# A change to a kernel

A Trainium2 kernel in raw Bass. Each change is traced through the code before it is run; then its result is given, and at the end why.

## The inputs

From the reference program:

~~~python
kernel_name = 'mk_prb_d1_jaxref_r8_c470a9'
~~~

The reference program's inputs, by name, type and shape:

~~~text
L0_attn_x: float32 [16, 512, 128]
L0_attn_Wq: float32 [128, 1024]
L0_attn_Wk: float32 [128, 1024]
L0_attn_Wv: float32 [128, 1024]
L0_attn_Wo: float32 [1024, 128]
L0_attn_bo: float32 [128]
L0_attn_rel_pos_bias: float32 [16, 128]
L0_ffn_wqkv: float32 [2, 128, 1536]
L0_ffn_q_scale: float32 [2, 64]
L0_ffn_k_scale: float32 [2, 64]
L0_ffn_wo: float32 [2, 512, 128]
L0_ffn_ln_g: float32 [2, 128]
L0_ffn_ln_b: float32 [2, 128]
L0_ffn_w1: float32 [2, 128, 682]
L0_ffn_b1: float32 [2, 682]
L0_ffn_w2: float32 [2, 341, 128]
L0_ffn_b2: float32 [2, 128]
~~~

## The kernel

This version passes the check below. Parts that the changes do not touch are left out, as marked.

~~~python
import numpy as np
import concourse.bass as bass
from concourse import mybir
from contextlib import ExitStack
F32 = mybir.dt.float32
F32R = mybir.dt.float32r
ALU = mybir.AluOpType
ACT = mybir.ActivationFunctionType
AX = mybir.AxisListType
P = 128
B, T, D = 16, 512, 128
TT = T // P
NT = B * TT
H, DH = 16, 64
HP = H // 2
HD = H * DH
NREL = 128
EXT = 384
NEG = -1.0e30
LN_EPS = 1e-5
FH = 8
FI = FH * DH
FC = FI // P
WIN = 64
HID = 341
CH = [128, 128, 85]
DEPTH = 2
# ... lines 28 to 33 left out
def at(b, per, k):
    if isinstance(b, int):
        return max(per * b + k, 0)
    return b * per + k
def pair_slots(eng, slot, extra=0):
# ... lines 39 to 63 left out
def y_step(b, p, par):
    if p >= 4:
        return (b, p - 4, par) if has_scores(b) else None
    if isinstance(b, int) and b == 0:
        return None
# ... lines 69 to 75 stand in the diff
            return ctx.enter_context(nc.sbuf_tensor(name, shape, dt))
# ... lines 77 to 87 stand in the diff
        rstd = sb("rstd", [P, TT])
        mhalf = sb("mhalf", [P, TT])
        xb = sb("xb", [P, 2, TT, D])
        yacc = sb("yacc", [P, TT, D])
# ... lines 92 to 96 left out
        L = sb("L", [P, RING, 2, LSZ])
# ... lines 98 to 100 left out
        PT = sb("PT", [P, 5, T])
        o = sb("o", [P, 4, T])
        Lf = L[:].rearrange("p r h k -> p (r h k)")
        raw = Lf[:, 0:3 * HD]
# ... lines 105 to 108 left out
        ps_t, ps_o, ps_item = bank[4:6], bank[6], bank[7]
# ... lines 110 to 124 left out
        s_gate_dve = sem("gate_dve")
        s_gate_pool = sem("gate_pool")
# ... lines 127 to 130 left out
        s_st = sem("stats_done")
# ... lines 132 to 135 left out
        s_xf = sem("xf_kept")
# ... lines 137 to 139 left out
        s_k, s_kh, s_kl = sem("k_done"), sem("k_hi_out"), sem("k_lo_out")
        s_V, s_Ve = sem("v_done"), sem("v_out")
        s_S = [sem("scores_a_done"), sem("scores_b_done")]
        s_L = sem("logits_done")
        s_E = sem("exp_done")
        s_R = sem("rinv_done")
        s_N = sem("probs_done")
        s_T = sem("probsT_done")
        s_C = {"D": sem("probsT_out_dve"), "A": sem("probsT_out_act")}
        s_PV = [sem("pv_a_done"), sem("pv_b_done")]
        s_O = sem("heads_out")
        s_Y = sem("y_done")
        s_Ya = sem("y_added")
        s_out = [sem("stored_first"), sem("stored_second")]
        block = ctx.enter_context(nc.Block())
        xv = x.rearrange("b (t p) d -> p (b t) d", p=P)
        ov = out.rearrange("b (t p) d -> p (b t) d", p=P)
        def copy_fill(eng, copy, engine, tail, k, how=()):
# ... lines 158 to 164 left out
        def _(sp):
            def weight(n, W):
                sp.dma_start(raw[:, n * HD:n * HD + HD], W).then_inc(s_w[n], 16)
            def hankel_rows(n):
                sp.dma_start(hankel[:, 4 * n:4 * n + 4, :],
                             bass.AP(ext_dram.tensor, 4 * n * EXT, [[1, P], [EXT, 4], [1, 2 * P]])).then_inc(s_hank[n], 16)
            sp.dma_start(xb[:, 0], xv[:, 0:TT, :]).then_inc(s_x[0], 16)
            weight(0, Wq)
            sp.wait_ge(s_ext, 3)
            sp.dma_start(ext_dram, ext).then_inc(s_extd, 16)
            weight(1, Wk)
            sp.wait_ge(s_extd, 16)
            hankel_rows(0)
            weight(2, Wv)
            for n in range(1, 4):
                hankel_rows(n)
# ... lines 181 to 186 stand in the diff
                for half in range(2):
                    sp.wait_ge(s_Ya, at(b, HP, 7 + half))
                    sp.dma_start(ov[:, bass.ds(b * TT + 2 * half, 2), :],
                                 yacc[:, 2 * half:2 * half + 2, :]).then_inc(s_out[half], 16)
            for b in range(B):
# ... lines 192 to 197 stand in the diff
            nc.gpsimd.memset(flip, 0.0).then_inc(s_id0, 1)
            nc.gpsimd.memset(mhalf[:], -0.5).then_inc(s_mh, 1)
            pool.wait_ge(s_id0, 2)
            nc.gpsimd.affine_select(out=ident[:], in_=ident[:], compare_op=ALU.not_equal, fill=1.0, base=0,
                                    pattern=[[-1, P]], channel_multiplier=1).then_inc(s_id, 1)
# ... lines 203 to 228 left out
            def slot(b, p, par):
# ... lines 230 to 233 left out
                if before is not None:
# ... lines 235 to 237 left out
                    for a in range(2):
                        for i in range(TT):
                            t = L[:, h % RING, a, LOFF[i]:LOFF[i] + (i + 1) * P]
                            nc.gpsimd.tensor_scalar(t, t, rinv[:, h % RING, a, i:i + 1], 1.0, ALU.mult,
                                                    ALU.mult).then_inc(s_N, 1)
                if p == 2 and has_scores(b) and has_next(b):
# ... lines 244 to 249 stand in the diff
            act.dma_start(ext[:, P:P + NREL], rel).then_inc(s_rel, 16)
            act.dma_start(bo_b[:], bo.partition_broadcast(P)).then_inc(s_bo, 16)
            for n, hi in enumerate((wq_hi, wk_hi)):
                act.wait_ge(s_w[n], 16)
                nc.scalar.activation(hi[:], raw[:, n * HD:n * HD + HD], ACT.Copy).then_inc(s_whi[n], 1)
# ... lines 255 to 392 left out
                        copy_fill(dve, nc.vector.tensor_copy, "D", tail, k)
# ... lines 394 to 585 left out
def tile_slots(eng, slot, lag=TT + 1):
# ... lines 587 to 597 left out
def batch_slots(eng, slot, lag):
    for b in range(B + lag):
        slot(b, b % 2)
def batch_back(b, lag):
    if isinstance(b, int) and not 0 <= b - lag < B:
        return None
    return b - lag
def load_shifted(sp, hs, xf, b, t, s_hs):
    x_t = xf[:, bass.ds(b * TT + t, 1), :].squeeze(1)
    half = D // 2
    sp.dma_start(hs[:, t, 0:half], x_t[:, 0:half]).then_inc(s_hs, 16)
    sp.dma_start(hs[1:P, t, half:D], x_t[0:P - 1, half:D]).then_inc(s_hs, 16)
    if t > 0:
        x_p = xf[:, bass.ds(b * TT + t - 1, 1), :].squeeze(1)
        sp.dma_start(hs[0:1, t, half:D], x_p[P - 1:P, half:D]).then_inc(s_hs, 16)
def load_shifted_batch(sp, hs, xf, b, r, s_hs):
    x_b = xf[:, bass.ds(b * TT, TT), :]
    half = D // 2
    sp.dma_start(hs[:, r, :, 0:half], x_b[:, :, 0:half]).then_inc(s_hs, 16)
    sp.dma_start(hs[1:P, r, :, half:D], x_b[0:P - 1, :, half:D]).then_inc(s_hs, 16)
# ... lines 618 to 630 stand in the diff
    hT_hi, hT_lo, w_hi, w_lo = w["hT_hi"], w["hT_lo"], w["w_hi"], w["w_lo"]
    sq, ssq, rn = w["sq"], w["ssq"], w["rn"]
    ab, qkr, qT, kT, v, vm = w["ab"], w["qkr"], w["qT"], w["kT"], w["v"], w["vm"]
    L, rmax, nmax, rsum, rinv, PT, OT = (w[n] for n in ("L", "rmax", "nmax", "rsum", "rinv", "PT", "OT"))
    tab, mask, ident_r = w["tab"], w["mask"], w["ident_r"]
    block_ctx = nc.Block()
    block = block_ctx.__enter__()
# ... lines 638 to 657 stand in the diff
            if two is not None:
                vb, vt = two
                sp.wait_ge(sem["v_out"], at(vb, TT, vt + 1))
# ... lines 661 to 681 stand in the diff
            one, two, three = (tile_back(b, t, k) for k in range(1, 4))
            def rotate(k, tile):
                if tile is None:
                    return
                tb, tt = tile
                pool.wait_ge(sem[("q_products", "k_products")[k]], at(tb, TT, tt + 1))
                pool.wait_ge(sem[("qT_done", "kT_done")[k]], at(tb, TT, tt - 1))
                for s in range(2):
                    nc.gpsimd.tensor_tensor(halves(qkr[:, tt % 2, k], s), halves(ab[:, tt % 2, k, 0], s),
                                            halves(ab[:, tt % 2, k, 1], 1 - s), ALU.add).then_inc(
                                                sem[("q_rotated", "k_rotated")[k]], 1)
            rotate(1, two)
            rotate(0, one)
            if three is not None:
                tb, tt = three
                pool.wait_ge(sem["rinv_even"], at(tb, TT, tt + 1))
                a = L[:, tt % 2, 0]
                nc.gpsimd.tensor_tensor(a, a, rinv[:, tt % 2, 0].unsqueeze(2).to_broadcast([P, FC, P]),
                                        ALU.mult).then_inc(sem["probs_even"], 1)
            if one is not None:
                tb, tt = one
                r = tt % 2
                pool.wait_ge(sem["ssq"], at(tb, TT, tt + 1))
                for a in ("exp_even", "exp_odd"):
# ... lines 706 to 711 stand in the diff
        def slot(b, t):
            now, one, two, three, four = (tile_back(b, t, k) for k in range(5))
            def square(k):
                if now is None:
# ... lines 716 to 720 left out
            def exps(a, tile):
# ... lines 722 to 726 left out
                for k in range(FC):
                    nc.scalar.activation(L[:, ot % 2, a, k, :], ps_s[a][:, k * P:k * P + P], ACT.Exp,
                                         bias=nmax[:, ot % 2, a, k:k + 1], scale=rn[:, ot % 2, 2 * k + a:2 * k + a + 1],
                                         accum_out=rsum[:, ot % 2, a, k:k + 1]).then_inc(sem[("exp_even", "exp_odd")[a]], 1)
            def rotated_out(k):
                if two is None:
                    return
                ob, ot = two
# ... lines 735 to 741 stand in the diff
                if three is None:
                    return
                ob, ot = three
                act.wait_ge(sem["PT_done"], at(ob, 2 * TT, 2 * ot + a + 1))
                for n in ("pv_even", "pv_odd"):
                    act.wait_ge(sem[n], at(ob, TT, ot))
# ... lines 748 to 751 left out
                nc.scalar.activation(hT_hi[:, t % 2, :], ps_q[:, 0:P], ACT.Copy).then_inc(sem["hT_hi"], 1)
# ... lines 753 to 756 left out
            if four is not None:
                xb, xt = four
# ... lines 759 to 765 stand in the diff
                for a in ("pv_even", "pv_odd"):
                    act.wait_ge(sem[a], at(vb, TT, vt - 2))
                nc.scalar.activation(v[:, vt, :], ps_v[:], ACT.Copy).then_inc(sem["v_out"], 1)
            square(1)
            probs_out(0)
            probs_out(1)
            exps(0, two)
# ... lines 773 to 781 stand in the diff
            def inverse(a, tile):
                if tile is None:
                    return
                tb, tt = tile
                dve.wait_ge(sem[("exp_even", "exp_odd")[a]], at(tb, FC * TT, FC * tt + FC))
# ... lines 787 to 823 left out
                dve.wait_ge(sem["rn"], at(ib, TT, it - 1))
# ... lines 825 to 837 left out
                dve.wait_ge(sem["rn"], at(ob, TT, ot + 1))
# ... lines 839 to 848 left out
                nc.vector.tensor_tensor(a, ps_o[:, 0:D], a, ALU.add).then_inc(sem["x_out"], 1)
# ... lines 850 to 852 left out
                dve.wait_ge(sem["hT_hi"], at(b, TT, t + 1))
                nc.vector.tensor_tensor(hT_lo[:, t % 2, :], ps_q[:, 0:P], hT_hi[:, t % 2, :].bitcast(F32),
                                        ALU.subtract).then_inc(sem["hT_lo"], 1)
            if two is not None:
                ib, it = two
                dve.wait_ge(sem["rn"], at(ib, TT, it + 1))
                dve.wait_ge(sem["k_rotated"], at(ib, 2 * TT, 2 * it + 2))
                kr = qkr[:, it % 2, 1].rearrange("p (h e) -> p h e", h=FH)
                nc.vector.tensor_tensor(kr, kr, rn[:, it % 2, FH:2 * FH].unsqueeze(2).to_broadcast([P, FH, DH]),
# ... lines 862 to 867 stand in the diff
        pe.wait_ge(sem["w_lo"], 1)
        def slot(b, t):
# ... lines 870 to 879 stand in the diff
                ob, ot = tile
                if k == 0:
                    pe.wait_ge(sem["q_rotated"], at(ob, 2 * TT, 2 * ot + 2))
                else:
                    pe.wait_ge(sem["kr"], at(ob, TT, ot + 1))
                pe.wait_ge(sem[f"PT_out{k}"], at(ob, TT, ot - 1))
# ... lines 886 to 888 left out
            def scores():
                if three is None:
                    return
                ob, ot = three
                for a in range(2):
                    pe.wait_ge(sem[("exp_even", "exp_odd")[a]], at(ob, FC * TT, FC * ot))
                    nc.tensor.matmul(ps_s[a][:].rearrange("p (k j) -> p k j", k=FC), ident_r[:],
                                     mask[:, min(ot, 1), :].unsqueeze(1).to_broadcast([P, FC, P]), start=True, stop=False,
# ... lines 897 to 902 stand in the diff
                        for a in range(2):
                            r, q, o = slice(DH * a, DH * a + DH), slice(WIN * half, WIN * half + WIN), ot * P + WIN * half
                            last = nc.tensor.matmul(ps_s[a][q, k * P:k * P + P], qT[r, k, q], kT[r, k, o:o + P],
                                                    start=False, stop=(k == FC - 1), skip_group_check=True)
# ... lines 907 to 918 left out
            def values():
                if four is None:
                    return
                tb, tt = four
                pe.wait_ge(sem["v_out"], at(tb, TT, tt + 1))
                per = 32 if tt > 0 else 16
                pe.wait_ge(sem[f"vm{tt}"], at(tb, per, per))
                if five is not None:
                    pe.wait_ge(sem["x_out"], at(five[0], TT, five[1] + 1))
                for a in range(2):
                    pe.wait_ge(sem[f"PT_out{a}"], at(tb, TT, tt + 1))
                for k in range(FC):
                    for half in range(2):
                        for a in range(2):
                            head, q = slice((2 * k + a) * DH, (2 * k + a) * DH + DH), slice(WIN * half, WIN * half + WIN)
                            o = k * P + WIN * half
                            last = nc.tensor.matmul(ps_o[DH * a:DH * a + DH, o:o + WIN], (vm, v)[half][:, tt, head],
                                                    PT[:, a, k, q], start=True, stop=True)
                            if k == FC - 1 and half == 1:
                                last.then_inc(sem[("pv_even", "pv_odd")[a]], 1)
            if one is not None:
                ib, it = one
                pe.wait_ge(sem["hT_lo"], at(ib, TT, it + 1))
# ... lines 942 to 952 left out
                pe.wait_ge(sem["OT_out"], at(xb, TT, xt + 1))
                for k in range(FC):
                    last = nc.tensor.matmul(ps_o[:, 0:D], OT[:, k, :], c["wo4"][:, k, :], start=(k == 0), stop=(k == FC - 1))
# ... lines 956 to 969 left out
def gated_mlp(nc, c, d, l, w):
    xf, ident, bank, sem = c["xf"], c["ident"], c["bank"], w["mlp"]
    ps_g, ps_a, ps_t, ps_y = bank[0:3], bank[3:6], bank[6], bank[7]
    stats, mv, ve, rstd, hn, hT, hT_hi, hT_lo, G, Hh = (w[n] for n in (
        "stats", "mv", "ve", "rstd", "hn", "mT", "mT_hi", "mT_lo", "G", "Hh"))
    hs, w1_hi, w1_lo = w["hs2"], w["w1_hi"], w["w1_lo"]
    block_ctx = nc.Block()
# ... lines 977 to 1012 stand in the diff
        def slot(b, r):
            one, two = batch_back(b, 1), batch_back(b, 2)
            def gelu(j):
                if two is None:
                    return
                act.wait_ge(sem["ga_done"], at(two, 6, 2 * j + 1))
                act.wait_ge(sem["H"], at(two, 3, j - 2))
                n = CH[j]
                nc.scalar.activation(G[0:n, j, :], ps_g[j][0:n, :], ACT.Gelu, bias=c["b1"][0:n, 3 + j:4 + j]).then_inc(sem["gelu"], 1)
            gelu(0)
# ... lines 1023 to 1029 stand in the diff
            gelu(1)
            gelu(2)
# ... lines 1032 to 1047 stand in the diff
                n = CH[j]
                dve.wait_ge(sem["gelu"], at(two, 3, j + 1))
                dve.wait_ge(sem["ga_done"], at(two, 6, 2 * j + 2))
                if j == 0:
                    dve.wait_ge(sem["y_done"], at(two, 1, -1))
# ... lines 1053 to 1072 stand in the diff
        batch_slots(dve, slot, 3)
    @block.tensor
    def _(pe):
        def slot(b, r):
            one, two, three = (batch_back(b, k) for k in range(1, 4))
# ... lines 1078 to 1085 left out
                    nc.tensor.matmul(ps[0:n, :], w1_hi[:, col], hT_lo[:, r, :], start=False, stop=True).then_inc(sem["ga_done"], 1)
# ... lines 1087 to 1090 left out
                        last = nc.tensor.matmul(ps_y[:, t * D:t * D + D], Hh[0:n, 1 - r, j, t * P:t * P + P], c["w2"][0:n, j, :],
                                                start=(j == 0), stop=(j == 2))
                return last
            if two is not None:
                pe.wait_ge(sem["w_lo"], 1)
                pe.wait_ge(sem["hT_lo"], at(two, 1, 1))
                pe.wait_ge(sem["H"], at(two, 3, -2))
            hidden(0)
            if three is not None:
                pe.wait_ge(sem["H"], at(three, 3, 3))
                pe.wait_ge(sem["x_out"], at(three, 1, 0))
                second(range(2))
            if one is not None:
                pe.wait_ge(sem["hn"], at(one, TT, TT))
                pe.wait_ge(sem["hT_hi"], at(one, 1, 0))
                for t in range(TT):
                    last = nc.tensor.transpose(ps_t[:, t * P:t * P + P], hn[:, t, :], ident[:])
                last.then_inc(sem["T_done"], 1)
            if three is not None:
                second(range(2, TT)).then_inc(sem["y_done"], 1)
            if two is not None:
                pe.wait_ge(sem["H"], at(two, 3, 0))
            hidden(1)
            hidden(2)
        batch_slots(pe, slot, 3)
    block_ctx.__exit__(None, None, None)
ATTN_SEMS = ["hs0", "hs1", "hs2", "hs3", "weights", "tab", "w_hi", "w_lo", "hT_done", "hT_hi", "hT_lo", "q_done", "k_done", "v_done",
             "v_out", "q_squared", "k_squared", "ssum", "ssq", "rn", "q_products", "k_products", "q_rotated", "k_rotated", "kr", "qT_done", "qT_out", "kT_done",
# ... lines 1119 to 1227 stand in the diff
    inv_freq = f(1.0) / np.power(f(10000.0), half / f(DH))
    t = np.arange(T, dtype=f)
    ang = t[:, None] * inv_freq[None, :].astype(f)
    base = (half + f(0.4 * DH)) / f(1.4 * DH)
    power = (t - T // 2) / f(WIN // 2)
    scale = np.power(base[None, :], power[:, None])
    cos, sin = np.cos(ang), np.sin(ang)
    both = lambda a, b: np.concatenate([a, b], axis=1).astype(f)
# ... lines 1236 to 1238 left out
def program(nc, x, Wq, Wk, Wv, Wo, bo, rel, wqkv, q_scale, k_scale, wo, ln_g, ln_b, w1, b1, w2, b2, rope, out, ext_dram):
    with ExitStack() as ctx:
        c = {"xf": ctx.enter_context(nc.sbuf_tensor("xf", [P, NT, D], F32)),
             "ident": ctx.enter_context(nc.sbuf_tensor("ident", [P, P], F32)),
# ... lines 1243 to 1250 stand in the diff
def kernel(**inputs):
    import numpy as _np
# ... lines 1253 to 1261 left out
    rope = rope_constants()
    arrays["rope"] = rope
    args.append(nc.dram_tensor("rope", rope.shape, _mybir.dt.float32, kind="ExternalInput").ap())
# ... lines 1265 to 1269 left out
~~~

## The check

Each version is built for the chip and then run in the instruction-level simulator with its race detector on. The run must end, and the outputs must be finite and agree with the reference within bounds. A version can fail by a data race, a semaphore race, a deadlock, NaN or inf, wrong values, a read of memory that it has not written, or a refusal by the build. The simulator fills memory that was never written with NaN and refuses most reads of bytes that still belong to an earlier tile. The race detector takes semaphore waits and drains, with what follows from them, as order. Queue order serves between TensorE's matmuls and transposes, except in the row-tile case below; on another engine it does not order a compute instruction's write after an earlier compute instruction's read, whatever the distance. It also counts as data races, when nothing orders them, two engines on one PSUM bank and 32-partition quadrant, reads included; two matmuls from different row tiles of one tiling mode into one bank and quadrant; and two Pool instructions in which different Q7 cores both read or both write the same 16 partitions, the cores being counted from each operand's start partition. A wait on an engine's compute instruction covers its earlier compute instructions. Most reads of SBUF or PSUM bytes last written under another tensor's name are refused, padding included.

## Change 1, to the kernel above

~~~diff
--- before.py
+++ after.py
@@ -69,7 +69,7 @@
     return (b - 1, p + 4, 1 - par)
 def copies(b, p, engine, upto):
     return at(b, HP * COPIER.count(engine), COPIER.count(engine) * p + COPIER[:upto].count(engine))
-def causal_attention(nc, c, x, Wq, Wk, Wv, Wo, bo, rel, out, ext_dram):
+def causal_attention(nc, c, d, w, x, Wq, Wk, Wv, Wo, bo, rel, out, ext_dram):
     xf, ident, bank = c["xf"], c["ident"], c["bank"]
     with ExitStack() as ctx:
         def sb(name, shape, dt=F32):
@@ -77,11 +77,11 @@
         def sem(name):
             return ctx.enter_context(nc.semaphore(name))
         wq_hi, wq_lo = sb("wq_hi", [P, HD], F32R), sb("wq_lo", [P, HD], F32R)
-        wk_hi, wk_lo = sb("wk_hi", [P, HD], F32R), sb("wk_lo", [P, HD], F32R)
-        wv_hi, wv_lo = sb("wv_hi", [P, HD], F32R), sb("wv_lo", [P, HD], F32R)
+        wk_hi, wk_lo = c["wk_hi"], sb("wk_lo", [P, HD], F32R)
+        wv_hi, wv_lo = c["wv_hi"], c["wv_lo"]
         wo = sb("wo_pairs", [P, HP, D])
         bo_b = sb("bo_b", [P, D])
-        bias_tab = sb("bias_tab", [P, H, T])
+        bias_tab = w["rows"]
         stats = sb("stats", [P, TT, 6])
         mv = sb("mv", [P, TT, 2])
         ve = sb("ve", [P, TT])
@@ -181,6 +181,14 @@
             sp.dma_start(xb[:, 1], xv[:, TT:2 * TT, :]).then_inc(s_x[1], 16)
             sp.dma_start(wo[:], Wo.rearrange("(c p) n -> p c n", p=P)).then_inc(s_wo, 16)
             def turn(b, par):
+                if b == B - 1:
+                    sp.wait_ge(s_L, at(b, 8 * HP, 8 * 4))
+                    load_attention_weights(sp, c, d, w, 0, w["s_load"])
+                if b == 1:
+                    sp.wait_ge(s_xf, 1)
+                    sp.wait_ge(w["s_hs_zero"], 1)
+                    for t in range(TT):
+                        load_shifted(sp, c["hs"], xf, 0, t, w["attn"][f"hs{t}"])
                 if not isinstance(b, int) or b < B - 2:
                     sp.wait_ge(s_Ya, at(b, HP, 2))
                     sp.dma_start(xb[:, par], xv[:, bass.ds(b * TT + 2 * TT, TT), :]).then_inc(s_x[par], 16)
@@ -192,6 +200,9 @@
                 turn(b, b % 2)
             for half in range(2):
                 sp.wait_ge(s_out[half], 16 * B)
+            sp.wait_ge(w["s_load"], 16 * 5)
+            for t in range(TT):
+                sp.wait_ge(w["attn"][f"hs{t}"], shifted_count(t))
         @block.gpsimd
         def _(pool):
             nc.gpsimd.memset(ident[:], 0.0).then_inc(s_id0, 1)
@@ -244,6 +255,14 @@
                     scale_of(b + 1)
                 if p == 4 and has_scores(b) and has_next(b):
                     keep(b + 1, 1 - par)
+                if (b, p) == (0, 6):
+                    build_masks(nc, pool, c, w)
+                for n in {(B - 1, 6): (0, 1, 2), (B - 1, 7): (3, 4, 5), (B, 0): (6, 7)}.get((b, p), ()):
+                    if n == 4:
+                        pool.wait_ge(s_V, HP * B)
+                    if n == 6:
+                        pool.wait_ge(s_k, HP * B)
+                    prepare_attention(nc, pool, c, w, n, w["s_load"])
             pair_slots(pool, slot, 1)
         @block.scalar
         def _(act):
@@ -618,13 +637,74 @@
     sp.dma_start(hs[0:1, r, 1:TT, half:D], x_b[P - 1:P, 0:TT - 1, half:D]).then_inc(s_hs, 16)
 def shifted_count(t):
     return 48 if t > 0 else 32
-def load_attention_weights(eng, c, d, l, s):
+def load_attention_weights(eng, c, d, w, l, s):
     def row(a):
-        return a[bass.ds(l, 1), :].to_broadcast([P, DH])
-    eng.dma_start(c["wqkv"][:], d["wqkv"][bass.ds(l, 1), :, :].squeeze(0)).then_inc(s, 16)
-    eng.dma_start(c["wo4"][:], d["wo"][bass.ds(l, 1), :, :].squeeze(0).rearrange("(c p) n -> p c n", p=P)).then_inc(s, 16)
+        return a[l:l + 1, :].to_broadcast([P, DH])
+    eng.dma_start(w["tab"], d["rope"].rearrange("(t p) k e -> p t k e", p=P)).then_inc(s, 16)
+    eng.dma_start(w["w_raw"], d["wqkv"][l]).then_inc(s, 16)
+    eng.dma_start(c["wo4"][:], d["wo"][l].rearrange("(c p) n -> p c n", p=P)).then_inc(s, 16)
     eng.dma_start(c["qk_scale"][:, 0, :], row(d["q_scale"])).then_inc(s, 16)
     eng.dma_start(c["qk_scale"][:, 1, :], row(d["k_scale"])).then_inc(s, 16)
+def prepare_attention(nc, pool, c, w, n, s_loaded):
+    sem, tab = w["attn"], w["tab"]
+    if n == 0:
+        pool.wait_ge(s_loaded, 16 * 5)
+    if n < 4:
+        nc.gpsimd.tensor_tensor(tab[:, :, n, :], tab[:, :, n, :],
+                                c["qk_scale"][:, n // 2, :].unsqueeze(1).to_broadcast([P, TT, DH]),
+                                ALU.mult).then_inc(sem["tab"], 1)
+    else:
+        some, t = ((0, 2), (2, 3))[(n - 4) // 2], w["w_two"][(n - 4) // 2]
+        raw = w["w_raw"][:, some[0] * FI:some[1] * FI]
+        if n % 2 == 0:
+            nc.gpsimd.tensor_copy(t[0], raw).then_inc(sem["w_hi"], 1)
+        else:
+            pool.wait_ge(sem["w_hi"], (n - 3) // 2)
+            nc.gpsimd.tensor_tensor(t[1], raw, t[0].bitcast(F32), ALU.subtract).then_inc(sem["w_lo"], 1)
+def build_masks(nc, pool, c, w):
+    s_prep, bands = w["s_prep"], w["bands"]
+    nc.gpsimd.memset(w["mhalf"][:], -0.5).then_inc(s_prep, 1)
+    nc.gpsimd.memset(c["hs"][:], 0.0).then_inc(w["s_hs_zero"], 1)
+    nc.gpsimd.tensor_copy(w["ident_r"][:], c["ident"][:]).then_inc(s_prep, 1)
+    nc.gpsimd.memset(bands[:], 0.0).then_inc(s_prep, 1)
+    pool.wait_ge(s_prep, 3)
+    nc.gpsimd.affine_select(out=bands[:, 0:2, :], in_=bands[:, 0:2, :], compare_op=ALU.is_ge, fill=NEG, base=0,
+                            pattern=[[0, 2], [1, P]], channel_multiplier=-1).then_inc(s_prep, 1)
+    nc.gpsimd.affine_select(out=bands[:, 2, :], in_=bands[:, 2, :], compare_op=ALU.is_ge, fill=NEG, base=WIN,
+                            pattern=[[1, P]], channel_multiplier=-1).then_inc(s_prep, 1)
+    pool.wait_ge(s_prep, 5)
+    nc.gpsimd.affine_select(out=bands[:, 0:2, :], in_=bands[:, 0:2, :], compare_op=ALU.is_ge, fill=NEG, base=WIN,
+                            pattern=[[0, 2], [-1, P]], channel_multiplier=1).then_inc(s_prep, 1)
+    nc.gpsimd.affine_select(out=bands[:, 2, :], in_=bands[:, 2, :], compare_op=ALU.is_ge, fill=NEG, base=0,
+                            pattern=[[-1, P]], channel_multiplier=1).then_inc(s_prep, 1)
+    pool.wait_ge(s_prep, 7)
+    nc.gpsimd.memset(bands[:, 0, 0:WIN], NEG).then_inc(s_prep, 1)
+    pool.wait_ge(s_prep, 8)
+    nc.gpsimd.tensor_copy(w["mask"][0:WIN], bands[0:WIN, 0:2, :]).then_inc(s_prep, 1)
+    nc.gpsimd.tensor_copy(w["mask"][WIN:P], bands[WIN:P, 2:3, :].to_broadcast([WIN, 2, P])).then_inc(s_prep, 1)
+    pool.wait_ge(s_prep, 10)
+def batch_statistics(nc, dve, w, b):
+    sem, hs, stats, mv, ve = w["mlp"], w["hs2"], w["stats"], w["mv"], w["ve"]
+    dve.wait_ge(sem[f"hs{b % 2}"], 48 * (b // 2 + 1))
+    for t in range(TT):
+        nc.vector.bn_stats(stats[:, t, :], hs[:, b % 2, t, :]).then_inc(sem["stats"], 1)
+    dve.wait_ge(sem["stats"], at(b, TT, TT))
+    dve.wait_ge(sem["hn"], at(b, TT, 0))
+    dve.sem_inc(w["gate_dve"], 1)
+    for t in range(TT):
+        nc.vector.bn_aggr(mv[:, t, :], stats[:, t, :]).then_inc(sem["mv"], 1)
+    dve.wait_ge(sem["mv"], at(b, TT, TT))
+    nc.vector.tensor_scalar(ve[:], mv[:, :, 1], LN_EPS, None, ALU.add).then_inc(sem["ve"], 1)
+def batch_scale(nc, pool, w, b):
+    pool.wait_ge(w["mlp"]["ve"], b + 1)
+    nc.gpsimd.tensor_tensor(w["rstd"][:], w["ve"][:], w["mhalf"][:, 0:TT], ALU.pow).then_inc(w["mlp"]["rstd"], 1)
+def batch_normalise(nc, dve, w, b):
+    sem = w["mlp"]
+    dve.wait_ge(sem["rstd"], b + 1)
+    dve.wait_ge(sem["T_done"], b)
+    for t in range(TT):
+        nc.vector.tensor_scalar(w["hn"][:, t, :], w["hs2"][:, b % 2, t, :], w["mv"][:, t, 0:1], w["rstd"][:, t:t + 1],
+                                ALU.subtract, ALU.mult).then_inc(sem["hn"], 1)
 def local_attention(nc, c, d, l, w):
     xf, ident, bank, hs, sem = c["xf"], c["ident"], c["bank"], c["hs"], w["attn"]
     ps_q, ps_k, ps_v, ps_s, ps_t, ps_o = bank[0], bank[1], bank[2], bank[3:5], bank[5:7], bank[7]
@@ -638,20 +718,20 @@
     @block.sync
     def _(sp):
         s = sem["weights"]
-        sp.dma_start(c["w1"][:], d["w1"][bass.ds(l, 1), :, :].squeeze(0)).then_inc(s, 16)
-        sp.dma_start(c["w2"][:, 0:2, :], d["w2"][bass.ds(l, 1), 0:2 * P, :].squeeze(0).rearrange("(c p) n -> p c n", p=P)).then_inc(s, 16)
-        sp.dma_start(c["w2"][0:CH[2], 2, :], d["w2"][bass.ds(l, 1), 2 * P:HID, :].squeeze(0)).then_inc(s, 16)
-        sp.dma_start(c["w2"][CH[2]:CH[2] + 1, 2, :], d["b2"][bass.ds(l, 1), :]).then_inc(s, 16)
+        sp.dma_start(c["w1"][:], d["w1"][l]).then_inc(s, 16)
+        sp.dma_start(c["w2"][:, 0:2, :], d["w2"][l, 0:2 * P, :].rearrange("(c p) n -> p c n", p=P)).then_inc(s, 16)
+        sp.dma_start(c["w2"][0:CH[2], 2, :], d["w2"][l, 2 * P:HID, :]).then_inc(s, 16)
+        sp.dma_start(c["w2"][CH[2]:CH[2] + 1, 2, :], d["b2"][l:l + 1, :]).then_inc(s, 16)
         with nc.allow_non_contiguous_dma(reason="a few columns, once a layer"):
-            sp.dma_start(c["ln"][:, 0:1], d["ln_g"][bass.ds(l, 1), :].rearrange("l p -> p l")).then_inc(s, 16)
-            sp.dma_start(c["ln"][:, 1:2], d["ln_b"][bass.ds(l, 1), :].rearrange("l p -> p l")).then_inc(s, 16)
+            sp.dma_start(c["ln"][:, 0:1], d["ln_g"][l:l + 1, :].rearrange("l p -> p l")).then_inc(s, 16)
+            sp.dma_start(c["ln"][:, 1:2], d["ln_b"][l:l + 1, :].rearrange("l p -> p l")).then_inc(s, 16)
             for part in range(2):
                 for j in range(3):
                     o = part * HID + j * P
                     sp.dma_start(c["b1"][0:CH[j], part * 3 + j:part * 3 + j + 1],
-                                 d["b1"][bass.ds(l, 1), o:o + CH[j]].rearrange("l p -> p l")).then_inc(s, 16)
+                                 d["b1"][l:l + 1, o:o + CH[j]].rearrange("l p -> p l")).then_inc(s, 16)
         def slot(b, t):
-            if not isinstance(b, int) or 0 < b < B:
+            if 0 < b < B:
                 sp.wait_ge(sem["hT_done"], at(b, TT, t - TT + 1))
                 load_shifted(sp, hs, xf, b, t, sem[f"hs{t}"])
             two = tile_back(b, t, 2)
@@ -661,21 +741,26 @@
                 sp.dma_start(vm[WIN:P, vt, :], v[0:WIN, vt, :]).then_inc(sem[f"vm{vt}"], 16)
                 if vt < TT - 1:
                     sp.dma_start(vm[0:WIN, vt + 1, :], v[WIN:P, vt, :]).then_inc(sem[f"vm{vt + 1}"], 16)
+            if b in (4, 5) and t == 0:
+                sp.wait_ge(w["s_fill"], 4)
+                sp.wait_ge(sem["x_out"], 2 * TT)
+                load_shifted_batch(sp, w["hs2"], xf, b - 4, b - 4, w["mlp"][f"hs{b - 4}"])
+            if (l, b, t) == (0, 6, 0):
+                sp.dma_start(w["acc"][:], d["out"].rearrange("b (t p) d -> p (b t) d", p=P)).then_inc(w["s_acc"], 16)
         tile_slots(sp, slot, lag=2)
-        sp.wait_ge(sem["x_out"], 2 * TT)
-        for b in range(2):
-            load_shifted_batch(sp, w["hs2"], xf, b, b, w["mlp"][f"hs{b}"])
         for b in range(2):
             sp.wait_ge(w["mlp"][f"hs{b}"], 48)
         sp.wait_ge(s, 16 * 12)
     @block.gpsimd
     def _(pool):
-        for n in w["mlp"].values():
-            pool.sem_clear(n)
-        for k in range(4):
-            nc.gpsimd.tensor_tensor(tab[:, :, k, :], w["rope"][:, :, k, :],
-                                    c["qk_scale"][:, k // 2, :].unsqueeze(1).to_broadcast([P, TT, DH]),
-                                    ALU.mult).then_inc(sem["tab"], 1)
+        if l > 0:
+            for n in w["mlp"].values():
+                pool.sem_clear(n)
+        else:
+            nc.gpsimd.memset(kT[:, :, 0:WIN], 0.0).then_inc(w["s_fill"], 1)
+            nc.gpsimd.memset(vm[0:WIN, 0, :], 0.0).then_inc(w["s_fill"], 1)
+            nc.gpsimd.memset(w["hs2"][:], 0.0).then_inc(w["s_fill"], 1)
+            nc.gpsimd.memset(w["Hh"][:, :, 2, :], 1.0).then_inc(w["s_fill"], 1)
         def halves(a, r):
             return a.rearrange("p (h r e) -> p h r e", h=FH, r=2)[:, :, r, :]
         def slot(b, t):
@@ -706,6 +791,14 @@
                     pool.wait_ge(sem[a], at(tb, FC * TT, FC * (tt - 1)))
                 pool.wait_ge(sem["kr"], at(tb, TT, tt - 1))
                 nc.gpsimd.tensor_tensor(rn[:, r, :], ssq[:, r, :], w["mhalf"][:], ALU.pow).then_inc(sem["rn"], 1)
+            if (b, t) == (B, 2):
+                pool.wait_ge(sem["weights"], 16 * 12)
+                nc.gpsimd.tensor_copy(w["w1_hi"][:], c["w1"][:]).then_inc(w["mlp"]["w_hi"], 1)
+                pool.wait_ge(w["mlp"]["w_hi"], 1)
+                nc.gpsimd.tensor_tensor(w["w1_lo"][:], c["w1"][:], w["w1_hi"][:].bitcast(F32),
+                                        ALU.subtract).then_inc(w["mlp"]["w_lo"], 1)
+            if (b, t) == (B, 3):
+                batch_scale(nc, pool, w, 0)
         tile_slots(pool, slot)
     @block.scalar
     def _(act):
@@ -735,7 +828,7 @@
                 act.wait_ge(sem[("qT_done", "kT_done")[k]], at(ob, TT, ot + 1))
                 for a in ("scores_even", "scores_odd"):
                     act.wait_ge(sem[a], at(ob, TT, ot))
-                dst = (qT[:], kT[:, :, WIN + ot * P:WIN + ot * P + P])[k]
+                dst = (qT, kT[:, :, WIN + ot * P:WIN + ot * P + P])[k]
                 nc.scalar.activation(dst, ps_t[k][:].rearrange("p (c q) -> p c q", c=FC), ACT.Copy).then_inc(
                     sem[("qT_out", "kT_out")[k]], 1)
             def probs_out(a):
@@ -759,7 +852,7 @@
                 act.wait_ge(sem["pv_even"], at(xb, TT, xt + 1))
                 act.wait_ge(sem["pv_odd"], at(xb, TT, xt + 1))
                 act.wait_ge(sem["wo_done"], at(xb, TT, xt))
-                nc.scalar.activation(OT[:], ps_o[:].rearrange("p (c q) -> p c q", c=FC), ACT.Copy).then_inc(sem["OT_out"], 1)
+                nc.scalar.activation(OT, ps_o[:].rearrange("p (c q) -> p c q", c=FC), ACT.Copy).then_inc(sem["OT_out"], 1)
             if one is not None:
                 vb, vt = one
                 act.wait_ge(sem["v_done"], at(vb, TT, vt + 1))
@@ -773,9 +866,6 @@
         tile_slots(act, slot)
     @block.vector
     def _(dve):
-        nc.vector.tensor_copy(w_hi[:], c["wqkv"][:]).then_inc(sem["w_hi"], 1)
-        dve.wait_ge(sem["w_hi"], 1)
-        nc.vector.tensor_tensor(w_lo[:], c["wqkv"][:], w_hi[:].bitcast(F32), ALU.subtract).then_inc(sem["w_lo"], 1)
         dve.wait_ge(sem["tab"], 4)
         def slot(b, t):
             now, one, two, three, four, five = (tile_back(b, t, k) for k in range(6))
@@ -862,6 +952,11 @@
                                         ALU.mult).then_inc(sem["kr"], 1)
             table_product(1, 1)
             inverse(0, three)
+            if (b, t) == (B, 2):
+                batch_statistics(nc, dve, w, 0)
+            if (b, t) == (B + 1, 0):
+                batch_normalise(nc, dve, w, 0)
+                batch_statistics(nc, dve, w, 1)
         tile_slots(dve, slot)
     @block.tensor
     def _(pe):
@@ -870,10 +965,9 @@
             now, one, two, three, four, five = (tile_back(b, t, k) for k in range(6))
             def project(k, ps, tile):
                 ib, it = tile
-                col = slice(k * FI, k * FI + FI)
-                nc.tensor.matmul(ps[:], hT_hi[:, it % 2, :], w_hi[:, col], start=True, stop=False)
-                nc.tensor.matmul(ps[:], hT_lo[:, it % 2, :], w_hi[:, col], start=False, stop=False)
-                return nc.tensor.matmul(ps[:], hT_hi[:, it % 2, :], w_lo[:, col], start=False, stop=True)
+                nc.tensor.matmul(ps[:], hT_hi[:, it % 2, :], w_hi[k], start=True, stop=False)
+                nc.tensor.matmul(ps[:], hT_lo[:, it % 2, :], w_hi[k], start=False, stop=False)
+                return nc.tensor.matmul(ps[:], hT_hi[:, it % 2, :], w_lo[k], start=False, stop=True)
             def rotated_T(k, tile):
                 if tile is None:
                     return
@@ -897,6 +991,8 @@
                                      skip_group_check=True)
                 pe.wait_ge(sem["qT_out"], at(ob, TT, ot + 1))
                 pe.wait_ge(sem["kT_out"], at(ob, TT, ot + 1))
+                if (l, ob, ot) == (0, 0, 0):
+                    pe.wait_ge(w["s_fill"], 4)
                 pe.sem_inc(w["gate_pe"], 1)
                 for k in range(FC):
                     for half in range(2):
@@ -977,36 +1073,50 @@
     block = block_ctx.__enter__()
     @block.sync
     def _(sp):
-        load_attention_weights(sp, c, d, 1 - l, sem["weights"])
+        last = l == DEPTH - 1
+        if not last:
+            load_attention_weights(sp, c, d, w, l + 1, sem["weights"])
+        ov = d["out"].rearrange("b (t p) d -> p (b t) d", p=P)
         def slot(b, r):
-            if isinstance(b, int) and (b < 2 or b >= B):
-                return
-            sp.wait_ge(sem["hn"], at(b, TT, -TT))
-            load_shifted_batch(sp, hs, xf, b, r, sem[f"hs{r}"])
-        batch_slots(sp, slot, 0)
-        sp.wait_ge(sem["x_out"], 1)
-        for t in range(TT):
-            load_shifted(sp, c["hs"], xf, 0, t, w["attn"][f"hs{t}"])
-        for t in range(TT):
-            sp.wait_ge(w["attn"][f"hs{t}"], shifted_count(t))
-        sp.wait_ge(sem["weights"], 64)
+            if 2 <= b < B:
+                sp.wait_ge(sem["hn"], at(b, TT, -TT))
+                load_shifted_batch(sp, hs, xf, b, r, sem[f"hs{r}"])
+            if not last and b == 5:
+                sp.wait_ge(sem["x_out"], 1)
+                for t in range(TT):
+                    load_shifted(sp, c["hs"], xf, 0, t, w["attn"][f"hs{t}"])
+            three = batch_back(b, 3)
+            if last and three is not None:
+                sp.wait_ge(sem["x_out"], three + 1)
+                sp.dma_start(ov[:, three * TT:three * TT + TT, :],
+                             w["acc"][:, three * TT:three * TT + TT, :]).then_inc(w["s_stored"], 16)
+        batch_slots(sp, slot, 3)
+        if last:
+            sp.wait_ge(w["s_stored"], 16 * B)
+        else:
+            for t in range(TT):
+                sp.wait_ge(w["attn"][f"hs{t}"], shifted_count(t))
+            sp.wait_ge(sem["weights"], 16 * 5)
     @block.gpsimd
     def _(pool):
-        for n in w["attn"].values():
-            pool.sem_clear(n)
-        nc.gpsimd.tensor_copy(w1_hi[:], c["w1"][:]).then_inc(sem["w_hi"], 1)
-        pool.wait_ge(sem["w_hi"], 1)
-        nc.gpsimd.tensor_tensor(w1_lo[:], c["w1"][:], w1_hi[:].bitcast(F32), ALU.subtract).then_inc(sem["w_lo"], 1)
+        if l < DEPTH - 1:
+            for n in w["attn"].values():
+                pool.sem_clear(n)
         def slot(b, r):
             now, one = batch_back(b, 0), batch_back(b, 1)
             if one is not None:
                 pool.wait_ge(sem["hT_out"], at(one, 1, 1))
                 pool.wait_ge(sem["hT_hi"], at(one, 1, 1))
-                nc.gpsimd.tensor_tensor(hT_lo[:, 1 - r, :], hT[:], hT_hi[:, 1 - r, :].bitcast(F32),
+                nc.gpsimd.tensor_tensor(hT_lo[:, 1 - r, :], hT, hT_hi[:, 1 - r, :].bitcast(F32),
                                         ALU.subtract).then_inc(sem["hT_lo"], 1)
-            if now is not None:
-                pool.wait_ge(sem["ve"], at(b, 1, 1))
-                nc.gpsimd.tensor_tensor(rstd[:], ve[:], w["mhalf"][:, 0:TT], ALU.pow).then_inc(sem["rstd"], 1)
+            if now is not None and b > 0:
+                batch_scale(nc, pool, w, b)
+            if l < DEPTH - 1 and 5 <= b < 13:
+                prepare_attention(nc, pool, c, w, b - 5, sem["weights"])
+            if l == DEPTH - 1 and now is not None:
+                pool.wait_ge(w["s_acc"], 16)
+                a = w["acc"][:, b * TT:b * TT + TT, :]
+                nc.gpsimd.tensor_tensor(a, a, xf[:, b * TT:b * TT + TT, :], ALU.add).then_inc(sem["acc"], 1)
         batch_slots(pool, slot, 3)
     @block.scalar
     def _(act):
@@ -1023,7 +1133,7 @@
             if one is not None:
                 act.wait_ge(sem["T_done"], at(one, 1, 1))
                 act.wait_ge(sem["hT_lo"], at(one, 1, 0))
-                nc.scalar.activation(hT[:], ps_t[:], ACT.Identity, scale=c["ln"][:, 0:1], bias=c["ln"][:, 1:2]).then_inc(sem["hT_out"], 1)
+                nc.scalar.activation(hT, ps_t[:], ACT.Identity, scale=c["ln"][:, 0:1], bias=c["ln"][:, 1:2]).then_inc(sem["hT_out"], 1)
                 act.wait_ge(sem["ga_done"], at(one, 6, -6))
                 nc.scalar.activation(hT_hi[:, 1 - r, :], ps_t[:], ACT.Identity, scale=c["ln"][:, 0:1],
                                      bias=c["ln"][:, 1:2]).then_inc(sem["hT_hi"], 1)
@@ -1032,16 +1142,10 @@
         batch_slots(act, slot, 3)
     @block.vector
     def _(dve):
-        def gate():
-            dve.sem_inc(w["gate_dve"], 1)
         def slot(b, r):
             now, one, two, three = (batch_back(b, k) for k in range(4))
-            if one is not None:
-                dve.wait_ge(sem["rstd"], at(one, 1, 1))
-                dve.wait_ge(sem["T_done"], at(one, 1, 0))
-                for t in range(TT):
-                    nc.vector.tensor_scalar(hn[:, t, :], hs[:, 1 - r, t, :], mv[:, t, 0:1], rstd[:, t:t + 1],
-                                            ALU.subtract, ALU.mult).then_inc(sem["hn"], 1)
+            if one is not None and one > 0:
+                batch_normalise(nc, dve, w, one)
             def gated(j):
                 if two is None:
                     return
@@ -1053,20 +1157,13 @@
                 nc.vector.scalar_tensor_tensor(out=Hh[0:n, r, j, :], in0=ps_a[j][0:n, :], scalar=c["b1"][0:n, j:j + 1],
                                                in1=G[0:n, j, :], op0=ALU.add, op1=ALU.mult).then_inc(sem["H"], 1)
             gated(0)
-            if now is not None:
-                dve.wait_ge(sem[f"hs{r}"], at(b, 24, 48 - 24 * r) if not isinstance(b, int) else 48 * (b // 2 + 1))
-                for t in range(TT):
-                    nc.vector.bn_stats(stats[:, t, :], hs[:, r, t, :]).then_inc(sem["stats"], 1)
-                dve.wait_ge(sem["stats"], at(b, TT, TT))
-                dve.wait_ge(sem["hn"], at(b, TT, 0))
-                gate()
-                for t in range(TT):
-                    nc.vector.bn_aggr(mv[:, t, :], stats[:, t, :]).then_inc(sem["mv"], 1)
-                dve.wait_ge(sem["mv"], at(b, TT, TT))
-                nc.vector.tensor_scalar(ve[:], mv[:, :, 1], LN_EPS, None, ALU.add).then_inc(sem["ve"], 1)
+            if now is not None and b > 1:
+                batch_statistics(nc, dve, w, b)
             if three is not None:
                 dve.wait_ge(sem["y_done"], at(three, 1, 1))
-                a = xf[:, bass.ds(three * TT, TT), :]
+                if l == DEPTH - 1:
+                    dve.wait_ge(sem["acc"], three + 1)
+                a = (w["acc"] if l == DEPTH - 1 else xf)[:, three * TT:three * TT + TT, :]
                 nc.vector.tensor_tensor(a, ps_y[:].rearrange("p (t d) -> p t d", d=D), a, ALU.add).then_inc(sem["x_out"], 1)
             gated(1)
             gated(2)
@@ -1119,109 +1216,58 @@
              "kT_out", "scores_even", "scores_odd", "rmax", "nmax", "exp_even", "exp_odd", "rinv_even", "rinv_odd", "probs_even", "probs_odd",
              "PT_done", "PT_out0", "PT_out1", "vm0", "vm1", "vm2", "vm3", "pv_even", "pv_odd", "OT_out", "wo_done", "x_out"]
 MLP_SEMS = ["hs0", "hs1", "weights", "w_hi", "w_lo", "stats", "mv", "ve", "rstd", "hn", "T_done", "hT_out", "hT_hi", "hT_lo",
-            "ga_done", "gelu", "H", "y_done", "x_out"]
-def transformer(nc, c, d):
+            "ga_done", "gelu", "H", "y_done", "x_out", "acc"]
+def transformer_start(nc, ctx, c, w):
+    def sb(name, shape, dt=F32):
+        w[name] = ctx.enter_context(nc.sbuf_tensor("f_" + name, shape, dt))
+        return w[name]
+    c["hs"] = sb("hs", [P, TT, D])
+    c["wo4"] = sb("wo4", [P, FC, D])
+    c["qk_scale"] = sb("qk_scale", [P, 2, DH])
+    sb("mask", [P, 2, P], F32R), sb("ident_r", [P, P], F32R), sb("bands", [P, 3, P]), sb("mhalf", [P, 2 * FH])
+    rows = sb("rows", [P, H, T])
+    w["tab"] = rows[:, 0:2, :].rearrange("p h (t k e) -> p (h t) k e", k=4, e=DH)
+    w["w_raw"] = rows[:, 2:5, :].rearrange("p h k -> p (h k)")
+    c["wv_hi"], c["wv_lo"] = sb("wv_hi", [P, HD], F32R), sb("wv_lo", [P, HD], F32R)
+    c["wk_hi"] = sb("wk_hi", [P, HD], F32R)
+    w["w_two"] = ((c["wv_hi"][:], c["wv_lo"][:]), (c["wk_hi"][:, 0:FI], c["wk_hi"][:, FI:2 * FI]))
+    w["w_hi"], w["w_lo"] = ([w["w_two"][0][n][:, 0:FI], w["w_two"][0][n][:, FI:2 * FI], w["w_two"][1][n]] for n in range(2))
+    w["qT"], w["OT"] = (rows[:, n, :].rearrange("p (c q) -> p c q", c=FC) for n in (5, 6))
+    w["mT"] = rows[:, 7, :]
+    w["ab"] = rows[:, 8:16, :].rearrange("p (r x n) f -> p r x n f", r=2, x=2)
+    w["attn"] = {n: ctx.enter_context(nc.semaphore("attn_" + n)) for n in ATTN_SEMS}
+    for n in ("load", "prep", "hs_zero", "fill", "acc", "stored"):
+        w["s_" + n] = ctx.enter_context(nc.semaphore("f_" + n))
+def transformer(nc, c, d, w):
     with ExitStack() as ctx:
-        w = {}
         def sb(name, shape, dt=F32):
             w[name] = ctx.enter_context(nc.sbuf_tensor("f_" + name, shape, dt))
             return w[name]
-        c["hs"] = sb("hs", [P, TT, D])
-        c["wqkv"] = sb("wqkv", [P, 3 * FI])
-        c["wo4"] = sb("wo4", [P, FC, D])
-        c["qk_scale"] = sb("qk_scale", [P, 2, DH])
         c["w1"] = sb("w1", [P, 2 * HID])
         c["w2"] = sb("w2", [P, 3, D])
         c["b1"] = sb("b1", [P, 6])
         c["ln"] = sb("ln", [P, 2])
-        acc = sb("acc", [P, NT, D])
-        sb("rope", [P, TT, 4, DH]), sb("tab", [P, TT, 4, DH]), sb("mask", [P, 2, P], F32R), sb("ident_r", [P, P], F32R)
-        sb("bands", [P, 3, P]), sb("mhalf", [P, 2 * FH])
-        sb("w_hi", [P, 3 * FI], F32R), sb("w_lo", [P, 3 * FI], F32R)
+        sb("acc", [P, NT, D])
         sb("hT_hi", [P, 2, P], F32R), sb("hT_lo", [P, 2, P], F32R)
         sb("sq", [P, 2, 2, FI]), sb("ssum", [P, 2 * FH]), sb("ssq", [P, 2, 2 * FH])
-        sb("rn", [P, 2, 2 * FH]), sb("ab", [P, 2, 2, 2, FI]), sb("qkr", [P, 2, 2, FI])
-        sb("qT", [P, FC, P]), sb("kT", [P, FC, WIN + T]), sb("v", [P, TT, FI]), sb("vm", [P, TT, FI])
+        sb("rn", [P, 2, 2 * FH]), sb("qkr", [P, 2, 2, FI])
+        sb("kT", [P, FC, WIN + T]), sb("v", [P, TT, FI]), sb("vm", [P, TT, FI])
         sb("L", [P, 2, 2, FC, P]), sb("rmax", [P, 2, FC])
         for n in ("nmax", "rsum", "rinv"):
             sb(n, [P, 2, 2, FC])
-        sb("PT", [P, 2, FC, P]), sb("OT", [P, FC, P])
+        sb("PT", [P, 2, FC, P])
         sb("stats", [P, TT, 6]), sb("mv", [P, TT, 2]), sb("ve", [P, TT]), sb("rstd", [P, TT])
-        sb("hn", [P, TT, D]), sb("mT", [P, T]), sb("Hh", [P, 2, 3, T])
-        w["mT_hi"], w["mT_lo"] = (w[n][:, 0:2 * T].rearrange("p (r t) -> p r t", r=2) for n in ("w_hi", "w_lo"))
-        w["G"] = w["ab"][:].rearrange("p r x n f -> p (r x n) f")[:, 0:3, :]
+        sb("hn", [P, TT, D]), sb("Hh", [P, 2, 3, T])
+        sb("mT_hi", [P, 2, T], F32R), sb("mT_lo", [P, 2, T], F32R)
+        w["G"] = w["rows"][:, 8:11, :]
         sb("hs2", [P, 2, TT, D])
         sb("w1_hi", [P, 2 * HID], F32R), sb("w1_lo", [P, 2 * HID], F32R)
-        w["attn"] = {n: ctx.enter_context(nc.semaphore("attn_" + n)) for n in ATTN_SEMS}
         w["mlp"] = {n: ctx.enter_context(nc.semaphore("mlp_" + n)) for n in MLP_SEMS}
         w["gate_dve"] = ctx.enter_context(nc.semaphore("gate2_dve"))
         w["gate_pe"] = ctx.enter_context(nc.semaphore("gate2_pe"))
-        w["gate_pool"] = ctx.enter_context(nc.semaphore("gate2_pool"))
-        s_acc = ctx.enter_context(nc.semaphore("out_read_back"))
-        s_load = ctx.enter_context(nc.semaphore("layer0_loaded"))
-        s_prep = ctx.enter_context(nc.semaphore("tables_set"))
-        s_fill = ctx.enter_context(nc.semaphore("buffers_filled"))
-        s_sum = ctx.enter_context(nc.semaphore("summed"))
-        s_st = ctx.enter_context(nc.semaphore("stored"))
-        with nc.Block() as block:
-            @block.sync
-            def _(sp):
-                sp.dma_start(w["rope"][:], d["rope"].rearrange("(t p) k e -> p t k e", p=P)).then_inc(s_load, 16)
-                load_attention_weights(sp, c, d, 0, s_load)
-                sp.wait_ge(s_fill, 1)
-                for t in range(TT):
-                    load_shifted(sp, c["hs"], c["xf"], 0, t, w["attn"][f"hs{t}"])
-                sp.dma_start(acc[:], d["out"].rearrange("b (t p) d -> p (b t) d", p=P)).then_inc(s_acc, 16)
-                sp.wait_ge(s_load, 80)
-                for t in range(TT):
-                    sp.wait_ge(w["attn"][f"hs{t}"], shifted_count(t))
-            @block.vector
-            def _(dve):
-                nc.vector.memset(c["hs"][:], 0.0).then_inc(s_fill, 1)
-                nc.vector.memset(w["hs2"][:], 0.0).then_inc(s_fill, 1)
-                nc.vector.memset(w["Hh"][:, :, 2, :], 1.0).then_inc(s_fill, 1)
-                dve.wait_ge(s_fill, 3)
-            @block.gpsimd
-            def _(pool):
-                nc.gpsimd.memset(w["mhalf"][:], -0.5).then_inc(s_prep, 1)
-                nc.gpsimd.memset(w["bands"][:], 0.0).then_inc(s_prep, 1)
-                nc.gpsimd.memset(w["kT"][:, :, 0:WIN], 0.0).then_inc(s_prep, 1)
-                nc.gpsimd.memset(w["vm"][0:WIN, 0, :], 0.0).then_inc(s_prep, 1)
-                nc.gpsimd.tensor_copy(w["ident_r"][:], c["ident"][:]).then_inc(s_prep, 1)
-                pool.wait_ge(s_prep, 5)
-                bands = w["bands"]
-                nc.gpsimd.affine_select(out=bands[:, 0:2, :], in_=bands[:, 0:2, :], compare_op=ALU.is_ge, fill=NEG, base=0,
-                                        pattern=[[0, 2], [1, P]], channel_multiplier=-1).then_inc(s_prep, 1)
-                nc.gpsimd.affine_select(out=bands[:, 2, :], in_=bands[:, 2, :], compare_op=ALU.is_ge, fill=NEG, base=WIN,
-                                        pattern=[[1, P]], channel_multiplier=-1).then_inc(s_prep, 1)
-                pool.wait_ge(s_prep, 7)
-                nc.gpsimd.affine_select(out=bands[:, 0:2, :], in_=bands[:, 0:2, :], compare_op=ALU.is_ge, fill=NEG, base=WIN,
-                                        pattern=[[0, 2], [-1, P]], channel_multiplier=1).then_inc(s_prep, 1)
-                nc.gpsimd.affine_select(out=bands[:, 2, :], in_=bands[:, 2, :], compare_op=ALU.is_ge, fill=NEG, base=0,
-                                        pattern=[[-1, P]], channel_multiplier=1).then_inc(s_prep, 1)
-                pool.wait_ge(s_prep, 9)
-                nc.gpsimd.memset(bands[:, 0, 0:WIN], NEG).then_inc(s_prep, 1)
-                pool.wait_ge(s_prep, 10)
-                nc.gpsimd.tensor_copy(w["mask"][0:WIN], bands[0:WIN, 0:2, :]).then_inc(s_prep, 1)
-                nc.gpsimd.tensor_copy(w["mask"][WIN:P], bands[WIN:P, 2:3, :].to_broadcast([WIN, 2, P])).then_inc(s_prep, 1)
-                pool.wait_ge(s_prep, 12)
-        with nc.Fori(0, DEPTH) as l:
+        for l in range(DEPTH):
             local_attention(nc, c, d, l, w)
             gated_mlp(nc, c, d, l, w)
-        with nc.Block() as block:
-            @block.vector
-            def _(dve):
-                dve.wait_ge(s_acc, 16)
-                for q in range(4):
-                    a = acc[:, 16 * q:16 * q + 16, :]
-                    nc.vector.tensor_tensor(a, a, c["xf"][:, 16 * q:16 * q + 16, :], ALU.add).then_inc(s_sum, 1)
-            @block.sync
-            def _(sp):
-                ov = d["out"].rearrange("b (t p) d -> p (b t) d", p=P)
-                for q in range(4):
-                    sp.wait_ge(s_sum, q + 1)
-                    sp.dma_start(ov[:, 16 * q:16 * q + 16, :], acc[:, 16 * q:16 * q + 16, :]).then_inc(s_st, 16)
-                sp.wait_ge(s_st, 64)
 def rope_constants():
     f = np.float32
     half = np.arange(0, DH, 2, dtype=f)
@@ -1243,8 +1289,10 @@
              "bank": [ctx.enter_context(nc.psum_tensor(f"bank{i}", [P, 512], F32)) for i in range(8)]}
         d = {"wqkv": wqkv, "q_scale": q_scale, "k_scale": k_scale, "wo": wo, "ln_g": ln_g, "ln_b": ln_b,
              "w1": w1, "b1": b1, "w2": w2, "b2": b2, "rope": rope, "out": out}
-        causal_attention(nc, c, x, Wq, Wk, Wv, Wo, bo, rel, out, ext_dram)
-        transformer(nc, c, d)
+        w = {}
+        transformer_start(nc, ctx, c, w)
+        causal_attention(nc, c, d, w, x, Wq, Wk, Wv, Wo, bo, rel, out, ext_dram)
+        transformer(nc, c, d, w)
 _INS = ["L0_attn_x", "L0_attn_Wq", "L0_attn_Wk", "L0_attn_Wv", "L0_attn_Wo", "L0_attn_bo", "L0_attn_rel_pos_bias",
         "L0_ffn_wqkv", "L0_ffn_q_scale", "L0_ffn_k_scale", "L0_ffn_wo", "L0_ffn_ln_g", "L0_ffn_ln_b", "L0_ffn_w1",
         "L0_ffn_b1", "L0_ffn_w2", "L0_ffn_b2"]
~~~

### Trace

1. The hunks in order.
- `causal_attention` takes `d, w`; `wk_hi`, `wv_hi`, `wv_lo` and `bias_tab` become views of `f_wk_hi`, `f_wv_hi`, `f_wv_lo`, `f_rows`.
- SP `turn`: weight loads at b=15 (`s_L`, `s_load`), `hs` loads at b=1 (`s_xf`, `s_hs_zero`, `hs0..3`); tail waits.
- Pool slot: `build_masks` at (0,6); `prepare_attention` n=0..7 at (15,6), (15,7), (16,0) (`s_V`, `s_k`).
- New helpers: loads into `tab`, `w_raw`; Pool hi/lo split; masks; batch statistics, scale, normalise.
- `local_attention` SP: static `l`, `hs2` loads at b=4,5, `acc` read-back (`s_fill`, `s_acc`).
- Pool: clears only for l>0, memsets at l=0, `w1` split at (16,2), scale at (16,3).
- ACT writes `qT`, `OT` as views; DVE drops the weight split and gains statistics; PE reads `w_hi[k]`, `w_lo[k]`, waits `s_fill`.
- `gated_mlp`: per-batch stores (`s_stored`), `acc` sums (`acc`), `prepare_attention` at b=5..12.
- Allocation: `transformer_start`; `qT`, `OT`, `mT`, `ab`, `G`, `tab`, `w_raw` alias `f_rows`; prologue and epilogue blocks go; `Fori` becomes `range`.

2. Row map of `f_rows` [128,16,512] fp32: `tab` rows 0-1 (1024 = 4·4·64 elements), `w_raw` rows 2-4 (1536 = 3·FI), `qT` 5, `OT` 6, `mT` 7, `ab` 8-15, `G` 8-10. Shapes fit. All share one name, so no foreign-name read arises; `G` aliased `ab` at the same offset before.

3. Do the loads at b=15 overwrite `bias_tab` rows 0-4 too early? `at(15, 64, 32)` = 992 on `s_L`. With HP=8 pairs a batch and 8 increments a pair (2 heads × TT=4, the loop shape of the Pool scaling), 992 is four pairs of batch 15, heads 0-7, which spans rows 0-4. The readers of `bias_tab` and the `s_L` increments are left out.

4. Does that SP wait block? `turn(15)` follows `turn(14)`, whose `s_Ya` wait is 14·8+8 = 120. The `x` load for batch 15 went out in `turn(13)`. Logits of batch 15 need nothing SP issues later except the freeing of `yacc`, issued in `turn(14)`. No cycle appears in the printed lines.

5. `hs` at b=1. SP waits `s_xf` ≥ 1 and `s_hs_zero` ≥ 1. The memset is on Pool at (0,6), during batch 0. `keep(b + 1, ...)` at p=4 handles later batches; the keep of batch 0 and its increment count are left out. Counts: `hs0` gets 2·16 = 32, `hs1..3` get 48, equal to `shifted_count`, awaited at the block's end.

6. `build_masks`: increments of `s_prep` run mhalf 1, `ident_r` 2, bands 3 (wait 3), two selects (5), two more (7), memset (8), two copies (10). The old block counted 5, 7, 9, 10, 12 with two more memsets; the difference of 2 holds throughout. The final copy reads `bands[64:128, 2]`, not read by its neighbour, and writes `mask[64:128]`, disjoint from `mask[0:64]`. The `ident` read needs an order after `s_id`; a Pool wait before (0,6) would lie in left-out lines.

7. `prepare_attention` in the causal block. n=0 waits `s_load` ≥ 80, five DMAs. n=0..3 touch disjoint `tab[:, :, n, :]`, all from partition 0. n=4 waits `s_V` ≥ 128 and writes `wv_hi` [128,1024] from `w_raw[0:1024]`; n=5 waits `w_hi` ≥ (5−3)//2 = 1 and writes `wv_lo`. n=6 waits `s_k` ≥ 128, writes `wk_hi[0:512]` from `w_raw[1024:1536]`; n=7 waits `w_hi` ≥ 2. If `s_V` and `s_k` count 8 a batch, 128 is the last PE read; those lines are left out. A Pool write into an F32R tile already exists for `w1_hi`, `w1_lo` and `hT_lo`. Slot (16,0) depends on `pair_slots(pool, slot, 1)`, left out; the test `isinstance(b, int)` with `has_scores(b)` suggests b=16 occurs.

8. PE entry wait. `pe.wait_ge(sem["w_lo"], 1)` is unchanged, while `w_lo` now gets two increments and `w_hi[2]`, `w_lo[2]` need the second. Both increments fall in the preceding block (causal for l=0, `gated_mlp` l=0 for l=1), so the value is 2 on entry. For l=0 the order rests on the block boundary, the kind of boundary the clears of `w["attn"]` rely on against the uses in the block before. The Trainium skill does not say what a block exit drains. `dve.wait_ge(sem["tab"], 4)` is met likewise.

9. Clears against new uses inside one block. In `local_attention` l=1, Pool clears `w["mlp"]` first. DMA increments of `hs0/hs1` come at b=4,5 after `x_out` ≥ 8, which descends from Pool's `rn` and rotations, issued after the clears. DVE's waits on `hs0`, `stats`, `hn`, `mv` at (16,2) follow its waits on `rn`. In `gated_mlp` l=0, Pool clears `w["attn"]`; SP's `hs` loads at b=5 follow `sem["x_out"]` ≥ 1, which descends from Pool's `hT_lo`. Pool's own waits on `w_hi` come later on the same sequencer. Ordered by chain in each case.

10. Moved statistics, counted. (16,2): batch 0 waits `hs0` ≥ 48, stats 4, `hn` ≥ 0, mv 4, `ve` → 1. Pool (16,3): `rstd` → 1. DVE (17,0): normalise 0 (`hn` → 4), statistics 1 (`hs1` ≥ 48, stats 8, `hn` ≥ 4, `ve` → 2); the rewrite of `ve` follows `rstd` ≥ 1, and the rewrite of `stats` follows the wait on mv. `gated_mlp`: Pool b=1 scales batch 1 after `ve` ≥ 2; DVE b=2 normalises 1 after `rstd` ≥ 2, `T_done` ≥ 1, then statistics 2 with `hs0` ≥ 96, loaded after `hn` ≥ `at(2,4,−4)` = 4. b=15: `hs1` ≥ 48·8. With lag TT+1 = 5, tile 63 plus 5 is 68 = slot (17,0), so it exists if `tile_slots` runs that far; `five` needs it.

11. Memsets at l=0 (`kT`, `vm`, `hs2`, `Hh`). PE waits `s_fill` ≥ 4 before the first scores, hence before `values`. SP waits it before the `hs2` loads. ACT writes `kT` columns from 64 up, disjoint from 0:64. SP's `vm` DMAs write `vm[64:128, vt]` and `vm[0:64, vt+1]`, never `vm[0:64, 0]`. The `Hh` memset covers all partitions, DVE later overwrites rows 0:85 in the next block.

12. `gated_mlp` l=0 rewrites. `tab`, `w_raw`, `wo4` load at block start; their readers had ended by the end of the previous block, and `mT` (row 7) and `G` (8-10) are clear of rows 0-4. `weights` reaches 80. `mT_hi/lo` are now separate, so the split at b=9..12 hits nothing live.

13. Last layer. `acc` is loaded at (0,6,0) from `out`, stored and awaited in the causal block. Pool waits `s_acc` ≥ 16, adds `xf[b]` (attention output), increments `acc` to b+1; DVE waits `acc` ≥ three+1 and adds `ps_y`; SP stores after `x_out` ≥ three+1; 16 stores give 256. The sum equals the old `acc + (ps_y + xf)` up to rounding. The stores to `out` follow the read-back through `s_acc`, `acc`, `x_out`.

14. Space. Transformer phase per partition: `xf` 32, `f_rows` 32, three weights 12, `acc` 32, `w1`+hi+lo 8, `sq` 8, `qkr` 8, `kT` 9, `v`, `vm` 16, `L` 8, `PT` 4, `Hh` 12, `mT_hi/lo` 8, `hs2` 4, `hs`, `wo4`, `hn` 6, `w2` 1.5, `ident`, masks, bands 3.6, `hT` 2, small under 1.5: about 207 KiB. In bytes: 32768·3 + 12288 + 8184 + 8192·4 (`sq`, `qkr`, `L`, `mT_hi/lo`) + 9216 + 16384 + 4096·2 + 12288 + 6144 + 1536 + 3648 + 2048 + about 1100 = 212,100. The Trainium skill, "SBUF — State Buffer", gives about 208 KiB usable; about 890 spare before padding. The causal phase grows about 7 KiB; its total cannot be formed.

15. Weighing. No printed line yields a certain fault. The riskiest new access is the DMA over `bias_tab` rows 0-4, closed by `sp.wait_ge(s_L, at(b, 8 * HP, 8 * 4))`. Residual risks: the narrow space margin, then orders held in left-out lines. The forecast is a pass.

Verdict before the run: it passes the check (chance of passing: 57 in 100).

### Result

The version passed the check. It also gave the right result on a Trainium2 chip.

## Why change 1 passed

A near version failed with a data race:

~~~text
RaceCondition: Serialization hazard (Pool instruction with Q7 core 0 reading SBUF partitions 64-79 then Pool instruction with Q7 core 4 reading SBUF partitions 64-79): the earlier instruction is Pool instruction #85 and engine Pool is only synchronized with Pool instructions through #83 when the current instruction issues; two Q7 cores both reading, or both writing, the same 16 SBUF partitions at the same time can corrupt data and hang the Pool engine (seen on trn2 hardware). Make the Pool engine wait for the earlier instruction's completion before it issues the current one.
Earlier instruction:
[cut]
~~~

From that version to this one:

~~~diff
--- before.py
+++ after.py
@@ -683,4 +683,5 @@
     nc.gpsimd.tensor_copy(w["mask"][0:WIN], bands[0:WIN, 0:2, :]).then_inc(s_prep, 1)
     nc.gpsimd.tensor_copy(w["mask"][WIN:P], bands[WIN:P, 2:3, :].to_broadcast([WIN, 2, P])).then_inc(s_prep, 1)
+    pool.wait_ge(s_prep, 10)
 def batch_statistics(nc, dve, w, b):
     sem, hs, stats, mv, ve = w["mlp"], w["hs2"], w["stats"], w["mv"], w["ve"]
~~~

The tightest place is the end of `build_masks`. Its last copy reads `bands[WIN:P, 2:3, :]`, from partition 64. The check counts Q7 cores from an operand's start partition, so core 0 reads partitions 64-79; an operand starting at partition 0 gives them to core 4. Two cores both reading the same 16 partitions unordered is a race by the check's rule and the message, which name partitions, not tensors.

`pool.wait_ge(s_prep, 10)` closes it: ten increments include both copies. Without it the last wait is `pool.wait_ge(s_prep, 8)`. That fits the message: #83 is likely the `NEG` memset and #85 the second copy. The later instruction is cut; it is likely the next slot's `tensor_scalar` on `L`. The two copies need no wait between them, covering partitions 0-63 and 64-127. The earlier kernel ended the same sequence with `pool.wait_ge(s_prep, 12)`.

The Trainium skill, "GPSIMD Engine Reference", says consecutive Pool instructions are no barrier between cores. The near version on a chip: not run.

The trace in hindsight. The forecast was right, but no step found what the last wait protects. Step 6 counted `s_prep` to 10 correctly, then compared the final copy's addresses with the copy before it; it skipped the core count and the next Pool instruction. Step 15 named another access as riskiest.

Step 14 is false in "about 1100": the small tensors total 1,248 bytes, so the sum is 212,248, not "212,100", with about 580 spare, not "890". Its "about 7 KiB" for the causal phase is low too: the new tensors there total 7,744 bytes, nearly 7.6 KiB.

Steps 3, 4, 5, 7 and 10, and the `ident` read in step 6, rested on left-out lines; step 8 on block-exit behaviour. The result settles that the build fits and the detector reports none of these.

To carry over. When Pool set-up code moves into the middle of a Pool stream, find each instruction whose operand starts at a partition other than 0, and check that a wait or an explicit drain orders it with each Pool instruction, before or after it, that also reads, or also writes, those partitions from another start, whatever tensor it touches.
